# A change to a kernel

A Trainium2 kernel in raw Bass. Each change is traced through the code before it is run; then its result is given, and at the end why.

## The inputs

From the reference program:

~~~python
kernel_name = 'mk_seq_preln_d2_jaxref_r8_fc35a2'
~~~

The reference program's inputs, by name, type and shape:

~~~text
L0_attn_x: float32 [16, 256, 256]
L0_attn_wq: float32 [256, 256]
L0_attn_wk: float32 [256, 256]
L0_attn_wv: float32 [256, 256]
L0_attn_wo: float32 [256, 256]
L0_ffn_w_gate_up: float32 [2048, 256]
L0_ffn_w_down: float32 [256, 1024]
L1_attn_Wq: float32 [256, 256]
L1_attn_bq: float32 [256]
L1_attn_Wk: float32 [256, 64]
L1_attn_bk: float32 [64]
L1_attn_Wv: float32 [256, 64]
L1_attn_bv: float32 [64]
L1_attn_Wo: float32 [64, 256]
L1_attn_bo: float32 [256]
L1_ffn_Wg: float32 [8, 256]
L1_ffn_W1: float32 [8, 176, 256]
L1_ffn_W2: float32 [8, 176, 256]
L1_ffn_W3: float32 [8, 256, 176]
~~~

## The kernel

This version passes the check below. Parts that the changes do not touch are left out, as marked.

~~~python
from contextlib import ExitStack
import numpy as np
import concourse.bass as bass
from concourse import mybir
F32 = mybir.dt.float32
F32R = mybir.dt.float32r
BF16 = mybir.dt.bfloat16
ALU = mybir.AluOpType
ACT = mybir.ActivationFunctionType
AX = mybir.AxisListType
P = 128
NSEQ, T, E = 16, 256, 256
NT = T // P
NC = E // P
# ... lines 15 to 20 left out
NB = 8
BT = 4
BN = BT * P
W0 = 3 * E
# ... lines 25 to 27 left out
def cols(start, size):
    return bass.ds(start, size)
class Names:
    pass
def live(seq):
    return not isinstance(seq, int) or 0 <= seq < NSEQ
# ... lines 34 to 53 left out
def build(nc, x_in, wqkv0, wo0, w_ff0, wq1, wkv1, bq1, bkv1, wo1, bo1, w_moe, w_gate,
          c_cos, c_sin, c_ident, c_mask, c_tri, c_sel, c_pick, out):
    ctx = ExitStack()
    with ctx:
# ... lines 58 to 62 left out
        wat_hi = sb("wat_hi", [P, NC * (W0 + E)], F32R)
        wat_lo = sb("wat_lo", [P, NC * (W0 + E)], F32R)
        wstage = sb("wstage", [P, WD_CHUNK])
        cos = sb("cos", [P, NT, HD])
        sin = sb("sin", [P, NT, HD])
        ident = sb("ident", [P, P])
        identb = sb("identb", [P, P], BF16)
        maskb = sb("maskb", [P, 4, P], BF16)
        half = sb("minus_half", [P, BT])
        bias = sb("bias_rows", [64, 2 * E], F32R)
        ones = sb("ones_rows", [64, P], F32R)
        wg_hi = sb("wg_hi", [P, NC * NEXP], F32R)
        wg_lo = sb("wg_lo", [P, NC * NEXP], F32R)
        tri = sb("tri", [P, NEXP, NEXP])
        mv = sb("mv", [P, BT, 2])
        st = sb("st", [P, BT, 6])
        rs = sb("rs", [P, 2, BT])
        nmr = sb("nmr", [P, BT])
        ps = [ctx.enter_context(nc.psum_tensor(f"bank{i}", [P, 512], F32)) for i in range(8)]
        setup = Names()
        setup.tick = ctx.enter_context(nc.semaphore("su_tick"))
        setup.x_first = ctx.enter_context(nc.semaphore("su_x_first"))
        setup.x_rest = ctx.enter_context(nc.semaphore("su_x_rest"))
# ... lines 86 to 91 stand in the diff
        setup.raw1 = ctx.enter_context(nc.semaphore("su_raw1"))
        setup.sum1 = ctx.enter_context(nc.semaphore("su_sum1"))
        setup.hi1 = ctx.enter_context(nc.semaphore("su_hi1"))
        setup.lo1 = ctx.enter_context(nc.semaphore("su_lo1"))
        setup.wg = ctx.enter_context(nc.semaphore("su_wg"))
        phase = Names()
        phase.done = ctx.enter_context(nc.semaphore("ph_done"))
        wf = Names()
        wf.in0 = ctx.enter_context(nc.semaphore("wf_in0"))
        wf.hi0 = ctx.enter_context(nc.semaphore("wf_hi0"))
        wf.lo0 = ctx.enter_context(nc.semaphore("wf_lo0"))
        wf.in1 = ctx.enter_context(nc.semaphore("wf_in1"))
        wf.hi1 = ctx.enter_context(nc.semaphore("wf_hi1"))
        wf.lo1 = ctx.enter_context(nc.semaphore("wf_lo1"))
        dram = [nc.dram_tensor(f"scr{b}{p}", [2, 2 * P, T], F32, kind="Internal").ap() for b in range(2) for p in range(2)]
        dram_m = [nc.dram_tensor(f"scrm{p}", [16, 2, T], F32, kind="Internal").ap() for p in range(2)]
        def wqkv_at(w, layer, c, c0, n):
            base = c * W0 if layer == 0 else c * E
            return w[:, base + c0:base + c0 + n]
        def wo_at(w, layer, c):
            base = NC * W0 + c * E if layer == 0 else NC * E
# ... lines 113 to 116 left out
        def plain(eng):
            eng.sem_inc(setup.tick, 1)
        def attention(L, region, block_no):
# ... lines 120 to 126 left out
            S.xn = ctx.enter_context(nc.semaphore(f"a{L}_xn"))
# ... lines 128 to 162 left out
            S.xr = ctx.enter_context(nc.semaphore(f"a{L}_xr"))
            xn = R.xn[L]
# ... lines 165 to 169 left out
            def pe_xT(pe, s, bank):
                pe.wait_ge(S.xn, s * 2 + 2)
                for c in range(NC):
                    for j in range(NT):
                        mm = pe.transpose(ps[bank][:, c * T + j * P:c * T + (j + 1) * P],
                                          xn[:, j, c * P:(c + 1) * P], ident[:, :])
                mm.then_inc(S.xT_ps, 1)
            def pe_proj(pe, s, p, bank, c0, n, signal):
                pe.wait_ge(S.xT_lo, s + 1)
                for j in range(NT):
# ... lines 180 to 182 left out
                    for c in range(NC):
                        xs = [t[:, p, c * T + j * P:c * T + (j + 1) * P] for t in (R.xT_hi, R.xT_lo)]
                        ws = [wqkv_at(w, L, c, c0, n) for w in (wat_hi, wat_lo)]
# ... lines 186 to 194 left out
            def pe_rows(pe, s, p, u):
# ... lines 196 to 201 left out
                if not (isinstance(s, int) and U * s + u < 2):
                    pe.wait_ge(S.mx, s * U + (u - 1))
                if kind == "A":
# ... lines 205 to 207 left out
                    for i, h in enumerate(heads):
# ... lines 209 to 211 left out
                else:
# ... lines 213 to 215 left out
                    for i, h in enumerate(heads):
# ... lines 217 to 225 left out
            def pe_main(pe, s, p, u):
# ... lines 227 to 232 left out
                if not (isinstance(s, int) and U * s + u < 2):
                    pe.wait_ge(S.ex, s * U + (u - 1))
                for i, h in enumerate(heads):
                    b, sl = A.stack(h)
                    if kind == "A":
                        o, keys, queries = ps[bank][:, i * T:(i + 1) * T], slice(0, P), slice(0, T)
                    else:
                        o, keys, queries = ps[bank][:, i * P:(i + 1) * P], slice(P, T), slice(P, T)
# ... lines 241 to 245 left out
            def pe_av(pe, s, p, g):
# ... lines 247 to 250 left out
                if g % 2 == 0 and not (isinstance(s, int) and A.OE * s + g // 2 < 1):
# ... lines 252 to 261 left out
            def pe_oN(pe, s, bank, tiles):
                pe.wait_ge(S.o_sb, s * A.OE + A.OE)
                for n, j in enumerate(tiles):
# ... lines 265 to 268 left out
            def pe_oT(pe, s, bank):
                pe.wait_ge(S.on_sb, s * 2 + 2)
                plain(pe)
# ... lines 272 to 277 left out
            def pe_out(pe, s, bank):
                pe.wait_ge(S.oT_lo, s + 1)
                w, nch = min(QC, P), max(1, QC // P)
                for j in range(NT):
# ... lines 282 to 284 left out
                    for c in range(nch):
                        xs = [t[0:w, c * T + j * P:c * T + (j + 1) * P] for t in (R.oT_hi, R.oT_lo)]
                        mm = split_mm(pe, o, xs, [wo_at(t, L, c) for t in (wat_hi, wat_lo)],
                                      start=(c == 0 and L == 0), stop=(c == nch - 1))
                mm.then_inc(S.o_ps, 1)
            def pe_step0(pe, t, p):
# ... lines 291 to 317 left out
                def proj_v():
                    if live(t + 1):
                        if live(t - 2):
                            pe.wait_ge(S.xr, t - 1)
# ... lines 322 to 331 left out
                def oN():
                    if live(t - 1):
                        if live(t + 1):
                            pe.wait_ge(S.v_sb, t + 2)
                        elif live(t - 2):
                            pe.wait_ge(S.xr, t - 1)
# ... lines 338 to 361 left out
            def pe_step1(pe, t, p):
# ... lines 363 to 377 left out
                if live(t - 1):
                    if live(t - 2):
                        pe.wait_ge(S.xr, t - 1)
# ... lines 381 to 400 left out
            def act_xn(act, s):
# ... lines 402 to 406 left out
                for j in range(NT):
                    nc.scalar.activation(xn[:, j:j + 1, :], x[:, cols(2 * s + j, 1), :], ACT.Identity,
                                         bias=nmr[:, j:j + 1], scale=rs[:, 1, j:j + 1]).then_inc(S.xn, 1)
            def act_xT(act, s, p, bank):
# ... lines 411 to 413 left out
                nc.scalar.copy(R.xT_hi[:, p, :], ps[bank][:, :]).then_inc(S.xT_hi, 1)
            def act_v(act, s, p, bank):
# ... lines 416 to 418 left out
                nc.scalar.copy(R.v[:, p, :, 0:H, 0:HD], ps[bank][:, :]
                               .rearrange("p (j h d) -> p j h d", j=NT, h=H)).then_inc(S.v_sb, 1)
            def act_hold(act, s, p, bank):
# ... lines 422 to 425 left out
                nc.scalar.copy(R.hold[:, p, :].rearrange("p (j n) -> p j n", j=NT), src).then_inc(S.hold, 1)
            def act_v_from_hold(act, s, p):
# ... lines 428 to 430 left out
                nc.scalar.copy(R.v[:, p, :, 0:H, 0:HD], R.hold[:, p, :]
                               .rearrange("p (j h d) -> p j h d", j=NT, h=H)).then_inc(S.v_sb, 1)
            def act_qkT(act, s, b, bank):
# ... lines 434 to 437 left out
                nc.scalar.copy(R.split[:, b, 0, 0:n], ps[bank][:, 0:n]).then_inc(S.qkT_hi, 1)
            def act_m(act, s, bank):
                act.wait_ge(S.m_ps, s + 1)
                if live(s - 1) and L == 0:
                    act.wait_ge(S.m_out, (s - 1) * 16 + 16)
                if live(s - 1) and L == 1:
                    act.wait_ge(S.main_ps, s * U)
                nc.scalar.copy(m_rows(0), ps[bank][0:H, 0:T]).then_inc(S.m_hi, 1)
            def act_exp(act, s, p, u):
# ... lines 447 to 449 left out
                if u % 3 == 0 and not (isinstance(s, int) and NG * s + g < 2):
# ... lines 451 to 459 left out
            def act_o(act, s, e):
# ... lines 461 to 464 left out
                nc.scalar.copy(R.o[:, n * e:n * (e + 1), :], ps[4][:, 0:n * T]
                               .rearrange("p (g q) -> p g q", g=n)).then_inc(S.o_sb, 1)
            def act_oT(act, s, bank):
# ... lines 468 to 471 left out
                nc.scalar.copy(R.oT_hi[0:w, 0:n], ps[bank][0:w, 0:n]).then_inc(S.oT_hi, 1)
            def act_step0(act, t, p):
# ... lines 474 to 503 left out
                exp(3, 2)
                if live(t):
                    act_o(act, t, 0)
                if live(t + 1):
                    act_m(act, t + 1, 7)
            def act_step1(act, t, p):
                q = 1 - p
                if live(t + 2):
                    act_qkT(act, t + 2, 0, 7)
                if live(t):
                    act_exp(act, t, p, 0)
                    act_exp(act, t, p, 1)
                if live(t + 3):
                    act_xT(act, t + 3, q, 5)
                if live(t):
                    act_exp(act, t, p, 2)
                if live(t + 4):
                    act_xn(act, t + 4)
                if live(t + 3):
# ... lines 523 to 532 stand in the diff
                if L == 0:
                    if isinstance(s, int) and s < 2:
                        dve.wait_ge(setup.x_first, 16)
                    else:
                        dve.wait_ge(setup.x_rest, 16)
                if live(s - 1):
                    dve.wait_ge(S.ln_mv, s * 2)
                for j in range(NT):
                    nc.vector.bn_stats(st[:, j, :], x[:, cols(2 * s + j, 1), :].rearrange("p a e -> p (a e)"))\
                        .then_inc(S.ln_st, 1)
                dve.wait_ge(S.ln_st, s * 2 + 2)
                if live(s - 1):
                    dve.wait_ge(S.ln_rs, (s - 1) * 4 + 4)
                plain(dve)
                for j in range(NT):
                    nc.vector.bn_aggr(mv[:, j, :], st[:, j, :]).then_inc(S.ln_mv, 1)
            def v_xT(dve, s, p, bank):
                dve.wait_ge(S.xT_hi, s + 1)
                nc.vector.tensor_tensor(R.xT_lo[:, p, :], ps[bank][:, :], R.xT_hi[:, p, :].bitcast(F32),
                                        ALU.subtract).then_inc(S.xT_lo, 1)
# ... lines 553 to 573 left out
            def v_qkT(dve, s, b, bank):
                dve.wait_ge(S.qkT_hi, s * A.RB + b + 1)
                n = A.NCH * T
                nc.vector.tensor_tensor(R.split[:, b, 1, 0:n], ps[bank][:, 0:n],
                                        R.split[:, b, 0, 0:n].bitcast(F32),
                                        ALU.subtract).then_inc(S.qkT_lo, 1)
            def v_max(dve, s, p, u):
                g, kind, heads = A.unit(u)
                bank = (U * p + u) % 2
                dve.wait_ge(S.rows_ps, s * U + u + 1)
                if u == 0:
                    if live(s - 2):
                        dve.wait_ge(S.m_ps, s - 1)
                j, n = (1, 2) if kind == "A" else (0, 4)
                nc.vector.tensor_reduce(R.negm[:, p, j, heads[0]:heads[0] + n],
                                        ps[bank][:, :].rearrange("p (h k) -> p h k", h=n),
                                        axis=AX.X, op=ALU.max, negate=True).then_inc(S.mx, 1)
            def v_m(dve, s, bank):
                dve.wait_ge(S.m_hi, s + 1)
                nc.vector.tensor_tensor(m_rows(1), ps[bank][0:H, 0:T], m_rows(0).bitcast(F32),
                                        ALU.subtract).then_inc(S.m_lo, 1)
            def v_on(dve, s, bank, tiles):
                dve.wait_ge(S.oN_ps, s * (2 // len(tiles)) + tiles[0] + 1)
# ... lines 597 to 600 left out
                for n, j in enumerate(tiles):
# ... lines 602 to 604 left out
                for n, j in enumerate(tiles):
# ... lines 606 to 610 left out
            def v_oT(dve, s, bank):
                dve.wait_ge(S.oT_hi, s + 1)
                w, n = min(QC, P), max(1, QC // P) * T
                nc.vector.tensor_tensor(R.oT_lo[0:w, 0:n], ps[bank][0:w, 0:n],
                                        R.oT_hi[0:w, 0:n].bitcast(F32), ALU.subtract).then_inc(S.oT_lo, 1)
            def v_res(dve, s, bank):
                dve.wait_ge(S.o_ps, s + 1)
                xs = x[:, cols(2 * s, 2), :]
                nc.vector.tensor_tensor(xs, ps[bank][:, :].rearrange("p (j e) -> p j e", j=NT), xs,
                                        ALU.add).then_inc(S.xr, 1)
            def v_step0(dve, t, p):
                q = 1 - p
                def maximum(g, i):
                    if live(t + 1):
                        v_max(dve, t + 1, q, 3 * g + i)
# ... lines 626 to 649 left out
                maximum(3, 0)
                if live(t + 3):
                    v_xT(dve, t + 3, q, 5)
                maximum(3, 1)
                if live(t - 1):
                    v_oT(dve, t - 1, 6)
                maximum(3, 2)
                if live(t + 1):
                    v_m(dve, t + 1, 7)
            def v_step1(dve, t, p):
                q = 1 - p
                if live(t + 2):
                    v_qkT(dve, t + 2, 0, 7)
                if live(t + 4):
                    v_ln(dve, t + 4)
                if live(t + 3):
                    v_xT(dve, t + 3, q, 5)
                if live(t - 1):
                    v_on(dve, t - 1, 6, [0, 1])
# ... lines 669 to 678 stand in the diff
                    v_m(dve, t + 1, 7)
                if live(t - 1):
                    v_res(dve, t - 1, 6)
            def p_ln(pool, s):
                pool.wait_ge(S.ln_mv, s * 2 + 2)
                if live(s - 1):
                    pool.wait_ge(S.xn, (s - 1) * 2 + 2)
                plain(pool)
                nc.gpsimd.tensor_scalar(rs[:, 0, 0:NT], mv[:, 0:NT, 1], EPS, None, ALU.add).then_inc(S.ln_rs, 1)
                pool.wait_ge(S.ln_rs, s * 4 + 1)
                nc.gpsimd.tensor_tensor(rs[:, 1, 0:NT], rs[:, 0, 0:NT], half[:, 0:NT], ALU.pow).then_inc(S.ln_rs, 1)
                pool.wait_ge(S.ln_rs, s * 4 + 2)
                plain(pool)
                for j in range(NT):
                    nc.gpsimd.tensor_scalar(nmr[:, j:j + 1], mv[:, j, 0:1], rs[:, 1, j:j + 1], -1.0,
                                            ALU.mult, ALU.mult).then_inc(S.ln_rs, 1)
            def p_rope(pool, s, b):
                pool.wait_ge(S.rope_t, s * (3 * A.RB) + 3 * (b + 1))
                nc.gpsimd.tensor_tensor(R.rot[:, b, :, 0:A.RC], R.rot[:, b, :, 0:A.RC],
                                        R.rot2[:, b, :, 0:A.RC], ALU.add).then_inc(S.r_ok, 1)
            def p_causal(pool, s, p, g):
# ... lines 700 to 702 left out
                plain(pool)
# ... lines 704 to 706 left out
            def p_weights(pool, n):
                chunk = WB_CHUNK if L == 0 else WD_CHUNK
                w_in, w_hi, w_lo = (wf.in0, wf.hi0, wf.lo0) if L == 0 else (wf.in1, wf.hi1, wf.lo1)
                pool.wait_ge(w_in, n * 16 + 16)
                hi, lo = (w[:, cols(n * chunk, chunk)] for w in (wff_hi, wff_lo))
                nc.gpsimd.tensor_copy(hi, wstage[:, 0:chunk]).then_inc(w_hi, 1)
                pool.wait_ge(w_hi, n + 1)
                nc.gpsimd.tensor_tensor(lo, wstage[:, 0:chunk], hi.bitcast(F32), ALU.subtract).then_inc(w_lo, 1)
# ... lines 715 to 740 left out
            def sp_weights(sp, n):
                chunk = WB_CHUNK if L == 0 else WD_CHUNK
                src, w_in, w_lo = (w_ff0, wf.in0, wf.lo0) if L == 0 else (w_moe, wf.in1, wf.lo1)
                if live(n - 1):
                    sp.wait_ge(w_lo, n)
                sp.dma_start(wstage[:, 0:chunk], src[:, cols(n * chunk, chunk)]).then_inc(w_in, 16)
# ... lines 747 to 753 left out
            def sp_half(sp, s, hf, p):
                done = S.half1 if hf else S.half0
                for stack, srcs, lay in ((R.Q, scrq, (0, 1, 0)), (R.K, scrk, (0, 0, 1))):
# ... lines 757 to 759 left out
                    for i, r in enumerate(lay):
# ... lines 761 to 800 left out
        def first_ln(eng, engine, old, new):
# ... lines 802 to 805 left out
            if engine == "pool":
                eng.wait_ge(old["ln"].xn, old["ln_tiles"])
                new["p_ln"](eng, 0)
        def run_attention(eng, layer, engine, following, t0=None):
# ... lines 810 to 821 left out
        def feed_forward(L, region):
            R = region
            NM = (INTER0 if L == 0 else INTER1) // P
            W1 = 2 * NM * P
            moe = L == 1
# ... lines 827 to 830 left out
            S.xn = ctx.enter_context(nc.semaphore(f"f{L}_xn"))
# ... lines 832 to 837 left out
            S.hh = ctx.enter_context(nc.semaphore(f"f{L}_hh"))
# ... lines 839 to 842 left out
            S.xr = ctx.enter_context(nc.semaphore(f"f{L}_xr"))
            S.stored = ctx.enter_context(nc.semaphore(f"f{L}_stored"))
            S.sc_ps = ctx.enter_context(nc.semaphore(f"f{L}_sc_ps"))
            S.gate = ctx.enter_context(nc.semaphore(f"f{L}_gate"))
            S.tanh = ctx.enter_context(nc.semaphore(f"f{L}_tanh"))
            S.w_ok = ctx.enter_context(nc.semaphore(f"f{L}_w_ok"))
            S.wT_ps = ctx.enter_context(nc.semaphore(f"f{L}_wT_ps"))
            S.wT_hi = ctx.enter_context(nc.semaphore(f"f{L}_wT_hi"))
            S.wT_lo = ctx.enter_context(nc.semaphore(f"f{L}_wT_lo"))
            S.wb_ps = ctx.enter_context(nc.semaphore(f"f{L}_wb_ps"))
            HH = 2 if moe else 1
            def last_user(n, m, depth):
                if m >= depth:
                    return n * NM + m - depth + 1
                return n * NM + 1 - NM + max(k for k in range(NM) if k % depth == m % depth)
            def used_before(n, m, depth):
                return not isinstance(n, int) or last_user(n, m, depth) > 0
            def w_up(w, c, col):
                return w[:, c * W1 + col:c * W1 + col + P]
            def w_down(w, m):
                return w[:, NC * W1 + m * E:NC * W1 + (m + 1) * E]
            def blk_live(n):
# ... lines 865 to 871 stand in the diff
                        pe.wait_ge(S.xT_lo, n * NC)
# ... lines 873 to 878 stand in the diff
                pe.wait_ge(S.xT_lo, n * NC + NC)
                for j in range(BT):
                    o = ps[6][:, j * NEXP:(j + 1) * NEXP]
                    for c in range(NC):
                        hi, lo = (t[:, p, c, j * P:(j + 1) * P] for t in (R.xF_hi, R.xF_lo))
                        gh, gl = (w[:, c * NEXP:(c + 1) * NEXP] for w in (wg_hi, wg_lo))
                        pe.matmul(o, hi, gh, start=(c == 0), stop=False)
                        pe.matmul(o, hi, gl, start=False, stop=False)
                        mm = pe.matmul(o, lo, gh, start=False, stop=(c == NC - 1))
                mm.then_inc(S.sc_ps, 1)
            def pe_wT(pe, n):
                pe.wait_ge(S.w_ok, n + 1)
                for j in range(BT):
                    mm = pe.transpose(ps[6][0:NEXP, j * P:(j + 1) * P], R.wexp[:, j, :], ident[:, :])
                mm.then_inc(S.wT_ps, 1)
            def act_xn(act, n):
                act.wait_ge(S.ln_rs, n * (BT + 2) + BT + 2)
                if blk_live(n - 1):
                    act.wait_ge(S.xT_ps, (n - 1) * NC + NC)
                for j in range(BT):
                    nc.scalar.activation(R.xnF[:, j:j + 1, :], x[:, cols(BT * n + j, 1), :], ACT.Identity,
                                         bias=nmr[:, j:j + 1], scale=rs[:, 1, j:j + 1]).then_inc(S.xn, 1)
            def act_xT(act, n, p, c):
                act.wait_ge(S.xT_ps, n * NC + c + 1)
                if c == 0 and blk_live(n - 2):
                    act.wait_ge(S.u_ps, (n - 2) * NM + NM)
                nc.scalar.copy(R.xF_hi[:, p, c, :], ps[6][:, :]).then_inc(S.xT_hi, 1)
            def act_wT(act, n, p):
                act.wait_ge(S.wT_ps, n + 1)
                if blk_live(n - 2):
                    act.wait_ge(S.wb_ps, (n - 2) * NM + NM)
                nc.scalar.copy(R.wT[0:NEXP, p, :], ps[6][0:NEXP, :]).then_inc(S.wT_hi, 1)
            def v_ln(dve, n):
                for j in range(BT):
                    nc.vector.bn_stats(st[:, j, :], x[:, cols(BT * n + j, 1), :].rearrange("p a e -> p (a e)"))\
                        .then_inc(S.ln_st, 1)
                dve.wait_ge(S.ln_st, n * BT + BT)
                if blk_live(n - 1):
                    dve.wait_ge(S.ln_rs, (n - 1) * (BT + 2) + BT + 2)
                plain(dve)
                for j in range(BT):
                    nc.vector.bn_aggr(mv[:, j, :], st[:, j, :]).then_inc(S.ln_mv, 1)
            def v_xT(dve, n, p, c):
                dve.wait_ge(S.xT_hi, n * NC + c + 1)
                nc.vector.tensor_tensor(R.xF_lo[:, p, c, :], ps[6][:, :], R.xF_hi[:, p, c, :].bitcast(F32),
                                        ALU.subtract).then_inc(S.xT_lo, 1)
            NGATE = 9
            def v_rank(dve, n):
                dve.wait_ge(S.sc_ps, n + 1)
                sc = R.sc[:, :, :]
                nc.vector.tensor_copy(sc, ps[6][:, 0:BT * NEXP].rearrange("p (j e) -> p j e", j=BT))\
                    .then_inc(S.gate, 1)
                dve.wait_ge(S.gate, n * NGATE + 1)
                for j in range(BT):
# ... lines 933 to 938 left out
                tri_b = tri[:, :, :].rearrange("p e f -> p (e f)").rearrange("p (o n) -> p o n", o=1)\
                    .to_broadcast([P, BT, NEXP * NEXP])
# ... lines 941 to 945 left out
            def v_select(dve, n):
# ... lines 947 to 953 left out
                if blk_live(n - 1):
# ... lines 955 to 960 left out
                mid_b = R.mid[:, :].rearrange("p (j o) -> p j o", o=1).to_broadcast([P, BT, NEXP])
                nc.vector.tensor_tensor(R.tz[:, :, :], R.sc[:, :, :], mid_b, ALU.subtract).then_inc(S.gate, 1)
            def v_weights(dve, n):
                dve.wait_ge(S.tanh, n + 1)
                if blk_live(n - 1):
# ... lines 966 to 969 left out
            def act_tanh(act, n):
                act.wait_ge(S.gate, n * NGATE + NGATE)
                if blk_live(n - 1):
                    act.wait_ge(S.w_ok, n)
                nc.scalar.activation(R.th[:, :, :], R.tz[:, :, :], ACT.Tanh).then_inc(S.tanh, 1)
            def v_wT(dve, n, p):
                dve.wait_ge(S.wT_hi, n + 1)
                nc.vector.tensor_tensor(R.wT[32:32 + NEXP, p, :], ps[6][0:NEXP, :],
                                        R.wT[0:NEXP, p, :].bitcast(F32), ALU.subtract).then_inc(S.wT_lo, 1)
            def p_ln(pool, n):
                k = BT + 2
                pool.wait_ge(S.ln_mv, n * BT + BT)
                if blk_live(n - 1):
                    pool.wait_ge(S.xn, (n - 1) * BT + BT)
                plain(pool)
                nc.gpsimd.tensor_scalar(rs[:, 0, :], mv[:, :, 1], EPS, None, ALU.add).then_inc(S.ln_rs, 1)
                pool.wait_ge(S.ln_rs, n * k + 1)
                nc.gpsimd.tensor_tensor(rs[:, 1, :], rs[:, 0, :], half[:, :], ALU.pow).then_inc(S.ln_rs, 1)
                pool.wait_ge(S.ln_rs, n * k + 2)
                plain(pool)
                for j in range(BT):
                    nc.gpsimd.tensor_scalar(nmr[:, j:j + 1], mv[:, j, 0:1], rs[:, 1, j:j + 1], -1.0,
                                            ALU.mult, ALU.mult).then_inc(S.ln_rs, 1)
            def turn(p, m):
                return (p * NM + m) % 2
            def banks(p, m):
                b = 2 * turn(p, m)
                return ps[b], ps[b + 1]
# ... lines 998 to 1005 stand in the diff
                for o, off, signal in ((g_bank, 0, S.g_ps), (u_bank, NM * P, S.u_ps)):
                    for c in range(NC):
                        wh, wl = (w_up(w, c, off + m * P) for w in (wff_hi, wff_lo))
                        xh, xl = R.xF_hi[:, p, c, :], R.xF_lo[:, p, c, :]
                        pe.matmul(o[:, :], wh, xh, start=(c == 0), stop=False)
# ... lines 1011 to 1021 stand in the diff
                    act.wait_ge(S.hh, (n * NM + m - 1) * HH)
                nc.scalar.activation(R.sg[:, turn(p, m), :], banks(p, m)[0][:, :], ACT.Silu).then_inc(S.silu, 1)
            def act_hi(act, n, p, m):
                act.wait_ge(S.hh, n * (NM * HH) + HH * (m + 1))
                if used_before(n, m, 4):
                    act.wait_ge(S.dn, last_user(n, m, 4))
                nc.scalar.copy(R.h_hi[:, m % 4, :], R.hf[:, turn(p, m), :]).then_inc(S.h_hi, 1)
            def v_h(dve, n, p, m):
                dve.wait_ge(S.u_ps, n * NM + m + 1)
                dve.wait_ge(S.silu, n * NM + m + 1)
                if not (isinstance(n, int) and n * NM + m < 2):
                    dve.wait_ge(S.h_lo, (n * NM + m - 1))
                h = R.hf[:, turn(p, m), :]
                nc.vector.tensor_tensor(h, banks(p, m)[1][:, :], R.sg[:, turn(p, m), :], ALU.mult).then_inc(S.hh, 1)
                if moe:
                    dve.wait_ge(S.wb_ps, n * NM + m + 1)
                    dve.wait_ge(S.hh, n * (NM * HH) + HH * m + 1)
                    nc.vector.tensor_tensor(h, ps[7][:, :], h, ALU.mult).then_inc(S.hh, 1)
            def v_lo(dve, n, p, m):
                dve.wait_ge(S.h_hi, n * NM + m + 1)
                nc.vector.tensor_tensor(R.h_lo[:, m % 4, :], R.hf[:, turn(p, m), :], R.h_hi[:, m % 4, :].bitcast(F32),
                                        ALU.subtract).then_inc(S.h_lo, 1)
            LAG = 2
            def pe_step(pe, n, p):
# ... lines 1046 to 1051 stand in the diff
                    elif blk_live(n):
                        pe_down(pe, n, m - LAG)
                    if blk_live(n + 1) and m in (PREP, PREP + 1):
                        pe_xT(pe, n + 1, m - PREP)
                    if moe and blk_live(n + 1):
                        if m == PREP + 2:
                            pe_scores(pe, n + 1, 1 - p)
                        if m == PREP + 5:
                            pe_wT(pe, n + 1)
                    if not blk_live(n) and m == LAG - 1:
                        break
            def pe_down(pe, n, m):
                pe.wait_ge(S.h_lo, n * NM + m + 1)
                if m == 0:
                    if blk_live(n - 1):
                        pe.wait_ge(S.xr, (n - 1) * 2 + 2)
                b = m % 4
                order = [0, 2, 1, 3]
                for j in order:
# ... lines 1071 to 1075 left out
                    mm = pe.matmul(o, lo, w_down(wff_hi, m), start=False, stop=(m == NM - 1 and j % 2 == 1),
# ... lines 1077 to 1079 left out
            def act_step(act, n, p):
                if not blk_live(n):
                    return
                for m in range(NM):
                    act_silu(act, n, p, m)
                    act_hi(act, n, p, m)
                    if blk_live(n + 1):
# ... lines 1087 to 1090 left out
                        if moe and m == PREP + 4:
                            act_tanh(act, n + 1)
                        if moe and m == PREP + 5:
                            act_wT(act, n + 1, 1 - p)
            def v_step(dve, n, p):
                for m in range(NM):
                    if blk_live(n):
                        v_h(dve, n, p, m)
                        v_lo(dve, n, p, m)
                    if blk_live(n + 1) and blk_live(n):
# ... lines 1101 to 1104 left out
                        if moe and m == PREP + 2:
                            v_rank(dve, n + 1)
                        if moe and m == PREP + 3:
                            v_select(dve, n + 1)
                        if moe and m == PREP + 4:
                            v_weights(dve, n + 1)
                        if moe and m == PREP + 5:
                            v_wT(dve, n + 1, 1 - p)
                    if m == LAG - 1 and blk_live(n - 1):
                        v_res(dve, n - 1)
                    if not blk_live(n) and m == LAG - 1:
                        break
            def v_res(dve, n):
                dve.wait_ge(S.dn, n * NM + NM)
                for r in range(2):
                    xs = x[:, cols(BT * n + 2 * r, 2), :]
                    nc.vector.tensor_tensor(xs, ps[4 + r][:, :].rearrange("p (j e) -> p j e", j=2), xs,
                                            ALU.add).then_inc(S.xr, 1)
            def p_step(pool, n, p):
                if blk_live(n + 1) and blk_live(n):
# ... lines 1125 to 1135 stand in the diff
                    v_xT(eng, 0, 0, 1)
                    if moe:
                        eng.wait_ge(setup.wg, 16)
                        nc.vector.tensor_copy(R.sel[:, :, :], R.selraw[:, :, :])
                        nc.vector.memset(R.wT[:, :, :].bitcast(F32), 0.0)
                        eng.drain().then_inc(setup.wg, 1)
                        v_rank(eng, 0)
                        v_select(eng, 0)
                        v_weights(eng, 0)
                        v_wT(eng, 0, 0)
                elif engine == "act":
                    act_xn(eng, 0)
                    act_xT(eng, 0, 0, 0)
                    act_xT(eng, 0, 0, 1)
                    if moe:
                        eng.wait_ge(setup.wg, 17)
                        act_tanh(eng, 0)
                        act_wT(eng, 0, 0)
                elif engine == "pe":
                    pe_xT(eng, 0, 0)
# ... lines 1156 to 1163 stand in the diff
        def run_feed_forward(eng, F, engine, following=None, between=None):
            step = F[engine]
            F["first"](engine, eng)
            step(eng, 0, 0)
            if between:
                between(eng, 0)
            step(eng, 1, 1)
            if between:
                between(eng, 1)
            with eng.Fori(1, NB // 2 - 1) as i:
                step(eng, i * 2, 0)
                step(eng, i * 2 + 1, 1)
            if between:
                between(eng, 2)
            step(eng, NB - 2, 0)
            step(eng, NB - 1, 1)
            if following:
                first_ln(eng, engine, F, following)
            step(eng, NB, 0)
# ... lines 1183 to 1185 left out
        RA = Names()
# ... lines 1187 to 1202 left out
        RA.xn, RA.on = (RA.rot2[:, 0], RA.rot[:, 1]), RA.rot2[:, 1]
# ... lines 1204 to 1208 left out
        RF = Names()
        RF.xnF = rf("xnF", [P, BT, E])
# ... lines 1211 to 1216 left out
        RF.sel = rf("sel", [64, INTER1 // P, P], F32R)
        RF.wT = rf("wT", [64, 2, BN], F32R)
        RF.selraw = rf("selraw", [64, INTER1 // P, P])
        RF.sc = rf("sc", [P, BT, NEXP])
        RF.gt = rf("gt", [P, BT, NEXP, NEXP])
        RF.eq = rf("eq", [P, BT, NEXP, NEXP])
        RF.rank = rf("rank", [P, BT, NEXP])
        RF.halfsel = rf("halfsel", [P, BT, NEXP])
        RF.tz = rf("tz", [P, BT, NEXP])
        RF.th = rf("th", [P, BT, NEXP])
        RF.mid = rf("mid", [P, BT])
        RF.wexp = rf("wexp", [P, BT, NEXP])
# ... lines 1229 to 1231 left out
        F1 = feed_forward(1, RF)
        raw0 = RA.v[:, :, :, :, :].rearrange("p a j h d -> p (a j h d)")
        NW0 = NC * (W0 + E)
# ... lines 1235 to 1241 left out
        def prepare_layer1(dve, part):
            if part == 0:
# ... lines 1244 to 1259 left out
            elif part == 1:
                dve.wait_ge(setup.sum1, 4)
                nc.vector.tensor_copy(wat_hi[:, 0:NQ1], sum1[:, :])
                nc.vector.tensor_copy(wat_hi[0:64, NQ1:NQ1 + E], rawo[0:64, 0:E])
# ... lines 1264 to 1268 left out
            elif part == 2:
                dve.wait_ge(setup.lo1, 1)
                nc.vector.tensor_tensor(wat_lo[:, 0:NQ1], sum1[:, :], wat_hi[:, 0:NQ1].bitcast(F32), ALU.subtract)
                nc.vector.tensor_tensor(wat_lo[0:64, NQ1:NQ1 + E], rawo[0:64, 0:E],
                                        wat_hi[0:64, NQ1:NQ1 + E].bitcast(F32), ALU.subtract)
                nc.vector.tensor_tensor(wg_lo[:, :], rawg[:, 0:NC * NEXP], wg_hi[:, :].bitcast(F32), ALU.subtract)
                nc.vector.tensor_tensor(bias[32:64, :], sumb[32:64, :], bias[32:64, :].bitcast(F32), ALU.subtract)
                dve.drain().then_inc(setup.lo1, 3)
        def ones_beside_v(pool, part):
            if part < 2:
                return
            pool.wait_ge(setup.lo1, 4)
            nc.gpsimd.memset(RA.v[:, :, :, :, HD:2 * HD], 1.0)
            pool.drain().then_inc(setup.hi1, 1)
        block = ctx.enter_context(nc.Block())
        @block.sync
        def _(sp):
            x_v = x_in.rearrange("b (j p) e -> p (b j) e", p=P)
            sp.dma_start(x[:, 0:2 * NT, :], x_v[:, 0:2 * NT, :]).then_inc(setup.x_first, 16)
            for dst, src in ((cos, c_cos), (sin, c_sin)):
                sp.dma_start(dst[:, :, :], src).then_inc(setup.const, 16)
            sp.dma_start(ident[:, :], c_ident).then_inc(setup.const, 16)
            sp.dma_start(tri[:, :, :], c_tri).then_inc(setup.const, 16)
            sp.dma_start(wstage[:, 0:P], c_mask).then_inc(setup.const, 16)
# ... lines 1293 to 1299 stand in the diff
            run_attention(sp, A0, "sp", F0)
            end_of_phase(sp, 1)
            sp.dma_start(rawm[:, 0:2 * E].rearrange("p (c n) -> p c n", c=NC),
                         wq1.rearrange("(c p) n -> p c n", p=P)).then_inc(setup.raw1, 16)
            sp.dma_start(rawm[:, 2 * E:2 * E + 2 * P].rearrange("p (c n) -> p c n", c=NC),
                         wkv1.rearrange("(c p) n -> p c n", p=P)).then_inc(setup.raw1, 16)
            sp.dma_start(rawo[0:64, 0:E], wo1).then_inc(setup.raw1, 16)
            sp.dma_start(rawg[:, 0:NC * NEXP].rearrange("p (c n) -> p c n", c=NC),
                         w_gate.rearrange("(c p) n -> p c n", p=P)).then_inc(setup.raw1, 16)
            sp.dma_start(pickraw, c_pick).then_inc(setup.raw1, 16)
            sp.wait_ge(setup.sum1, 2)
            for row in (0, 32):
                sp.dma_start(rawo[row:row + 1, E:2 * E], bq1).then_inc(setup.raw1, 16)
                sp.dma_start(rawo[row:row + 1, 2 * E:2 * E + P], bkv1).then_inc(setup.raw1, 16)
                sp.dma_start(rawo[row:row + 1, 3 * E:4 * E], bo1).then_inc(setup.raw1, 16)
            run_feed_forward(sp, F0, "sp", A1)
            end_of_phase(sp, 2)
            run_attention(sp, A1, "sp", F1)
# ... lines 1318 to 1324 stand in the diff
            nc.gpsimd.memset(half[:, :], -0.5).then_inc(setup.k_ones, 1)
            for n, b in enumerate((32, 96)):
                pool.wait_ge(setup.k_ones, n + 1)
# ... lines 1328 to 1334 stand in the diff
            run_attention(pool, A0, "pool", F0, t0=-2)
            end_of_phase(pool, 1)
            run_feed_forward(pool, F0, "pool", A1, ones_beside_v)
            end_of_phase(pool, 2)
            run_attention(pool, A1, "pool", F1, t0=1 - A1["ahead"])
            end_of_phase(pool, 3)
            run_feed_forward(pool, F1, "pool")
            end_of_phase(pool, 4)
# ... lines 1343 to 1350 stand in the diff
            run_feed_forward(act, F0, "act", A1)
            end_of_phase(act, 2)
            act.wait_ge(setup.hi1, 2)
            run_attention(act, A1, "act", F1)
            end_of_phase(act, 3)
            run_feed_forward(act, F1, "act")
            end_of_phase(act, 4)
        @block.vector
        def _(dve):
            dve.wait_ge(setup.const, 80)
            nc.vector.tensor_copy(identb[:, :], ident[:, :]).then_inc(setup.const_cp, 1)
            nc.vector.tensor_copy(maskb[:, :, :], wstage[:, 0:P].rearrange("p (o n) -> p o n", o=1)
# ... lines 1363 to 1371 stand in the diff
            nc.vector.memset(RA.mT.bitcast(F32), 0.0)
            dve.drain().then_inc(setup.sum1, 1)
            run_feed_forward(dve, F0, "dve", A1, prepare_layer1)
            end_of_phase(dve, 2)
            run_attention(dve, A1, "dve", F1, t0=1 - A1["ahead"])
            end_of_phase(dve, 3)
            run_feed_forward(dve, F1, "dve")
            end_of_phase(dve, 4)
        @block.tensor
# ... lines 1381 to 1387 stand in the diff
            end_of_phase(pe, 2)
            pe.wait_ge(setup.lo1, 4)
            run_attention(pe, A1, "pe", F1)
            end_of_phase(pe, 3)
            run_feed_forward(pe, F1, "pe")
            end_of_phase(pe, 4)
def constants():
    f = np.float32
    inv = (f(1.0) / np.power(f(10000.0), np.arange(0, HD, 2, dtype=f) / f(HD))).astype(f)
    ang = (np.arange(T, dtype=f)[:, None] * inv[None, :]).astype(f)
    c, s = np.cos(ang).astype(f), np.sin(ang).astype(f)
    cos = np.concatenate([c, c], 1).reshape(NT, P, HD).transpose(1, 0, 2)
    sin = np.concatenate([-s, s], 1).reshape(NT, P, HD).transpose(1, 0, 2)
    ident = np.eye(P, dtype=f)
    mask = np.where(np.arange(P)[None, :] > np.arange(P)[:, None], f(MASK), f(0.0)).astype(f)
    tri = np.broadcast_to(np.tril(np.ones((NEXP, NEXP), f), -1), (P, NEXP, NEXP))
    sel = np.zeros((64, INTER1), f)
    for e in range(NEXP):
        sel[e, e * HID:(e + 1) * HID] = 1.0
        sel[32 + e, e * HID:(e + 1) * HID] = 1.0
    sel = sel.reshape(64, INTER1 // P, P)
# ... lines 1409 to 1411 left out
    return {k: np.ascontiguousarray(v) for k, v in
            dict(c_cos=cos, c_sin=sin, c_ident=ident, c_mask=mask, c_tri=tri, c_sel=sel, c_pick=pick).items()}
def kernel(**inputs):
# ... lines 1415 to 1426 left out
    arrays = dict(
        x_in=i["L0_attn_x"],
        wqkv0=np.concatenate([i["L0_attn_wq"], i["L0_attn_wk"], i["L0_attn_wv"]], 1),
        wo0=i["L0_attn_wo"],
# ... lines 1431 to 1449 left out
~~~

## The check

Each version is built for the chip and then run in the instruction-level simulator with its race detector on. The run must end, and the outputs must be finite and agree with the reference within bounds. A version can fail by a data race, a semaphore race, a deadlock, NaN or inf, wrong values, a read of memory that it has not written, or a refusal by the build. The simulator fills memory that was never written with NaN and refuses most reads of bytes that still belong to an earlier tile.

## Change 1, to the kernel above

~~~diff
--- before.py
+++ after.py
@@ -86,6 +86,7 @@
         setup.w_raw = ctx.enter_context(nc.semaphore("su_w_raw"))
         setup.w_hi = ctx.enter_context(nc.semaphore("su_w_hi"))
         setup.k_ones = ctx.enter_context(nc.semaphore("su_k_ones"))
+        setup.wo_raw = ctx.enter_context(nc.semaphore("su_wo_raw"))
         setup.w_lo = ctx.enter_context(nc.semaphore("su_w_lo"))
         setup.const = ctx.enter_context(nc.semaphore("su_const"))
         setup.const_cp = ctx.enter_context(nc.semaphore("su_const_cp"))
@@ -523,10 +524,10 @@
                     act_hold(act, t + 3, q, 5)
                 if live(t - 1):
                     act_oT(act, t - 1, 6)
+                if live(t + 1):
+                    act_m(act, t + 1, 7)
                 if live(t):
                     act_o(act, t, 0)
-                if live(t + 1):
-                    act_m(act, t + 1, 7)
                 if live(t + 2):
                     act_v_from_hold(act, t + 2, p)
             def v_ln(dve, s):
@@ -669,10 +670,9 @@
                 if live(t + 1):
                     v_max(dve, t + 1, q, 0)
                     v_max(dve, t + 1, q, 1)
+                    v_max(dve, t + 1, q, 2)
                 if live(t + 3):
                     v_rope(dve, t + 3, 0, 5)
-                if live(t + 1):
-                    v_max(dve, t + 1, q, 2)
                 if live(t - 1):
                     v_oT(dve, t - 1, 6)
                 if live(t + 1):
@@ -865,7 +865,6 @@
                 return not isinstance(n, int) or 0 <= n < NB
             def pe_xT(pe, n, c):
                 if c == 0:
-                    pe.wait_ge(S.xn, n * BT + BT)
                     if blk_live(n - 1) and moe:
                         pe.wait_ge(S.wT_lo, n)
                     if blk_live(n - 1) and not moe:
@@ -873,6 +872,9 @@
                 else:
                     pe.wait_ge(S.xT_lo, n * NC + c)
                 for j in range(BT):
+                    if c == 0:
+                        pe.wait_ge(S.xn, n * BT + j + 1)
+                        plain(pe)
                     mm = pe.transpose(ps[6][:, j * P:(j + 1) * P], R.xnF[:, j, c * P:(c + 1) * P], ident[:, :])
                 mm.then_inc(S.xT_ps, 1)
             def pe_scores(pe, n, p):
@@ -998,8 +1000,6 @@
             def pe_up(pe, n, p, m):
                 if m == 0:
                     pe.wait_ge(S.xT_lo, n * NC + NC)
-                    if moe:
-                        pe.wait_ge(S.wT_lo, n + 1)
                 if not (isinstance(n, int) and n * NM + m < 2):
                     pe.wait_ge(S.hh, (n * NM + m - 1) * HH)
                 g_bank, u_bank = banks(p, m)
@@ -1011,11 +1011,13 @@
                         pe.matmul(o[:, :], wh, xl, start=False, stop=False)
                         mm = pe.matmul(o[:, :], wl, xh, start=False, stop=(c == NC - 1))
                     mm.then_inc(signal, 1)
-                if moe:
-                    if not (isinstance(n, int) and n * NM + m < 1):
-                        pe.wait_ge(S.hh, (n * NM + m) * HH)
-                    pe.matmul(ps[7][:, :], R.sel[:, m, :], R.wT[:, p, :], start=True, stop=True)\
-                        .then_inc(S.wb_ps, 1)
+            def pe_w(pe, n, p, m):
+                if m == 0:
+                    pe.wait_ge(S.wT_lo, n + 1)
+                if not (isinstance(n, int) and n * NM + m < 1):
+                    pe.wait_ge(S.hh, (n * NM + m) * HH)
+                pe.matmul(ps[7][:, :], R.sel[:, m, :], R.wT[:, p, :], start=True, stop=True)\
+                    .then_inc(S.wb_ps, 1)
             def act_silu(act, n, p, m):
                 act.wait_ge(S.g_ps, n * NM + m + 1)
                 if not (isinstance(n, int) and n * NM + m < 2):
@@ -1046,6 +1048,11 @@
                 for m in range(NM):
                     if blk_live(n):
                         pe_up(pe, n, p, m)
+                        if moe and m == 0 and isinstance(n, int) and n == 0:
+                            pe_wT(pe, 0)
+                            pe.wait_ge(setup.wg, 17)
+                        if moe:
+                            pe_w(pe, n, p, m)
                     if m < LAG:
                         if blk_live(n - 1):
                             pe_down(pe, n - 1, NM - LAG + m)
@@ -1125,11 +1132,11 @@
                     p_ln(pool, n + 1)
             def sp_step(sp, n, p):
                 if moe and blk_live(n - 1):
-                    if blk_live(n - 1):
-                        sp.wait_ge(S.xr, (n - 1) * 2 + 2)
                     dst = out.rearrange("b (j p) e -> p (b j) e", p=P)
-                    sp.dma_start(dst[:, cols(BT * (n - 1), BT), :], x[:, cols(BT * (n - 1), BT), :])\
-                        .then_inc(S.stored, 16)
+                    for r in range(2):
+                        sp.wait_ge(S.xr, (n - 1) * 2 + r + 1)
+                        tiles = cols(BT * (n - 1) + 2 * r, 2)
+                        sp.dma_start(dst[:, tiles, :], x[:, tiles, :]).then_inc(S.stored, 16)
             def prep_first(engine, eng):
                 if engine == "dve":
                     v_xT(eng, 0, 0, 0)
@@ -1156,8 +1163,6 @@
                     pe_xT(eng, 0, 1)
                     if moe:
                         pe_scores(eng, 0, 0)
-                        pe_wT(eng, 0)
-                        eng.wait_ge(setup.wg, 17)
             return dict(pe=pe_step, act=act_step, dve=v_step, pool=p_step, sp=sp_step, first=prep_first,
                         ln=S, ln_tiles=NB * BT, ln_smalls=NB * (BT + 2), v_ln=v_ln, p_ln=p_ln,
                         stored=S.stored)
@@ -1293,7 +1298,7 @@
             sp.dma_start(raw0[:, 0:NC * W0].rearrange("p (c n) -> p c n", c=NC),
                          wqkv0.rearrange("(c p) n -> p c n", p=P)).then_inc(setup.w_raw, 16)
             sp.dma_start(raw0[:, NC * W0:NW0].rearrange("p (c n) -> p c n", c=NC),
-                         wo0.rearrange("(c p) n -> p c n", p=P)).then_inc(setup.w_raw, 16)
+                         wo0.rearrange("(c p) n -> p c n", p=P)).then_inc(setup.wo_raw, 16)
             sp.dma_start(x[:, 2 * NT:, :], x_v[:, 2 * NT:, :]).then_inc(setup.x_rest, 16)
             sp.wait_ge(setup.const_cp, 3)
             sp.wait_ge(setup.k_ones, 3)
@@ -1318,7 +1323,7 @@
             end_of_phase(sp, 3)
             sp.dma_start(RF.selraw[:, :, :], c_sel).then_inc(setup.wg, 16)
             run_feed_forward(sp, F1, "sp")
-            sp.wait_ge(F1["stored"], 16 * NB)
+            sp.wait_ge(F1["stored"], 16 * NB * 2)
             end_of_phase(sp, 4)
         @block.gpsimd
         def _(pool):
@@ -1328,7 +1333,7 @@
                 nc.gpsimd.memset(RA.K[b:b + 32, :, :, :].bitcast(F32), 1.0).then_inc(setup.k_ones, 1)
             pool.wait_ge(setup.k_ones, 3)
             A0["pool"](pool, -3, 1)
-            pool.wait_ge(setup.w_lo, 1)
+            pool.wait_ge(setup.w_lo, 2)
             nc.gpsimd.memset(RA.v[:, :, :, :, HD:2 * HD], 1.0)
             pool.drain().then_inc(setup.hi1, 1)
             pool.wait_ge(setup.const_cp, 3)
@@ -1343,8 +1348,9 @@
         @block.scalar
         def _(act):
             A0["act"](act, -3, 1)
-            act.wait_ge(setup.w_raw, 32)
-            nc.scalar.copy(wat_hi[:, 0:NW0], raw0[:, 0:NW0]).then_inc(setup.w_hi, 1)
+            for n, part in enumerate((slice(0, NC * W0), slice(NC * W0, NW0))):
+                act.wait_ge((setup.w_raw, setup.wo_raw)[n], 16)
+                nc.scalar.copy(wat_hi[:, part], raw0[:, part]).then_inc(setup.w_hi, 1)
             act.wait_ge(setup.hi1, 1)
             run_attention(act, A0, "act", F0, t0=-2)
             end_of_phase(act, 1)
@@ -1363,9 +1369,10 @@
                                   .to_broadcast([P, 4, P])).then_inc(setup.const_cp, 1)
             nc.vector.memset(ones[:, :].bitcast(F32), 1.0).then_inc(setup.const_cp, 1)
             A0["dve"](dve, -3, 1)
-            dve.wait_ge(setup.w_hi, 1)
-            nc.vector.tensor_tensor(wat_lo[:, 0:NW0], raw0[:, 0:NW0], wat_hi[:, 0:NW0].bitcast(F32),
-                                    ALU.subtract).then_inc(setup.w_lo, 1)
+            for n, part in enumerate((slice(0, NC * W0), slice(NC * W0, NW0))):
+                dve.wait_ge(setup.w_hi, n + 1)
+                nc.vector.tensor_tensor(wat_lo[:, part], raw0[:, part], wat_hi[:, part].bitcast(F32),
+                                        ALU.subtract).then_inc(setup.w_lo, 1)
             run_attention(dve, A0, "dve", F0, t0=-2)
             end_of_phase(dve, 1)
             nc.vector.memset(rawo[0:64, E:4 * E], 0.0).then_inc(setup.sum1, 1)
@@ -1381,7 +1388,7 @@
         def _(pe):
             pe.wait_ge(setup.const_cp, 3)
             A0["pe"](pe, -3, 1)
-            pe.wait_ge(setup.w_lo, 1)
+            pe.wait_ge(setup.w_lo, 2)
             run_attention(pe, A0, "pe", F0, t0=-2)
             end_of_phase(pe, 1)
             run_feed_forward(pe, F0, "pe", A1)
~~~

### Trace

1. The diff, in order.
 - Setup names: a new semaphore `setup.wo_raw`.
 - `act_step1`: `act_m(t+1, 7)` moves ahead of `act_o(t)`; bank 7, bank 4, `m_rows(0)`, `R.o`.
 - `v_step1`: `v_max(t+1, q, 2)` moves ahead of `v_rope(t+3, 0, 5)`; banks 0/1, bank 5, `R.negm`.
 - `pe_xT` (feed-forward): the whole-block `S.xn` wait becomes one per `j`, with a `plain(pe)`; `R.xnF`, bank 6.
 - `pe_up`: loses the `S.wT_lo` wait and the bank 7 matmul, which become `pe_w`.
 - `pe_step`: calls `pe_w`, and for block 0 calls `pe_wT(pe, 0)` and waits `setup.wg` 17.
 - `sp_step`: the store becomes two halves, each behind its own `S.xr` count.
 - `prep_first` on PE: loses `pe_wT` and the `wg` wait.
 - sync block: the `wo0` load signals `wo_raw`; the final `stored` wait doubles.
 - pool, scalar, vector, tensor blocks: the layer-0 weight split is done in two parts; `w_lo` waits go from 1 to 2.

2. Weight split. Does each part wait for the DMA that writes it? `raw0[:, 0:NC * W0]` is loaded with `w_raw` 16 and `raw0[:, NC * W0:NW0]` with `wo_raw` 16. ACT waits `(setup.w_raw, setup.wo_raw)[n]` for 16, so part 0 reads the first range and part 1 the second. Each semaphore counts one DMA, so 16 means all of that load has landed, as the Trainium skill's DMA page requires. Splitting also means no partial mixed count can satisfy a wait.

3. DVE waits `w_hi` 1 for part 0 and 2 for part 1. ACT raises it in part order from one strict FIFO engine. Each subtract reads its own range of `raw0` and `wat_hi`. `w_lo` reaches 2 after both. PE waits 2 before `run_attention`. The pool memset of `RA.v`, which overlays `raw0`, also waits 2, which follows both DVE reads and, through `w_hi`, both ACT reads. ACT's later writes to `RA.v` wait `hi1`, raised after that memset. No printed waiter keeps the old values 32 or 1. The ranges 0..NC*W0 and NC*W0..NW0 tile the old 0..NW0, so nothing in `wat_lo` is left unwritten.

4. Semaphore budget: the skill gives the 256 on the core, of which some are reserved. One is added; the printed names in `setup`, `wf` and `phase` are about 22, and the omitted creation blocks span about 40 lines per attention and about 27 per feed-forward, taken twice, so the total is near 160. It likely fits.

5. `pe_xT`, n=0, c=0: j=0 waits `S.xn` 1, j=3 waits 4. `act_xn` writes `R.xnF[:, j]` in j order with `.then_inc(S.xn, 1)` each. For n=3 the values are 13 to 16, and 16 is the old n*BT+BT. Each transpose reads only its own `j`. For c=1, all four counts were already met on the same queue. Can bank 6 be overwritten too early now? Its guards, `S.wT_lo >= n` for moe and `S.xT_lo >= n * NC` otherwise, stay ahead of the loop. For n=0 the code is entered after `end_of_phase(pe, ...)`, whose body is left out. `act_xn(n+1)` still waits for all of block n's `xT_ps`, so the overwrite of `xnF` is ordered.

6. `plain(pe)` increments `setup.tick` from PE. No printed line waits on `tick`, so mixed increments there meet no wait.

7. Moved `wT_lo` wait. What did it cover inside `pe_up`? The g and u matmuls read `wff_hi`, `wff_lo`, `xF_hi` and `xF_lo`, and write `ps[b]`, `ps[b+1]` with b 0 or 2. They still wait `xT_lo` n*NC+NC and `hh`. None touches `R.wT` or bank 7. The bank 7 matmul, in `pe_w`, waits `wT_lo` n+1 at m=0 and `hh` (n*NM+m)*HH, with the same `n * NM + m < 1` exemption. At n=0, m=1 it waits `hh` 2, both DVE products of m=0, the second being the reader of `ps[7]`. At n=1, m=0 it waits NM*2. This is the old order, closed.

8. Block 0 start, the cycle question. PE: `pe_xT` twice, `pe_scores`, then `pe_up(0,0,0)`, then `pe_wT(0)`. `pe_up` needs only `xT_lo` 2, which DVE raises in `prep_first` before it waits for scores; the `hh` wait is skipped for 0. DVE then runs rank, select and weights. `v_weights` waits `tanh`; ACT's `act_tanh` needs `wg` 17, of which 16 come from SP's `c_sel` load and 1 from DVE, and `gate` 9 from DVE. `w_ok` 1 then releases `pe_wT`, `act_wT` follows on `wT_ps` 1, and `v_wT` raises `wT_lo` 1, releasing `pe_w`. No link needs `act_silu` or `v_h`, which come later on ACT and DVE. The chain ends.

9. Is bank 6 safe there? `pe_up` writes banks 0 and 1 only. `pe_wT` writes bank 6 after `w_ok`, which follows DVE's `tensor_copy` of the scores out of bank 6. `R.sel` and the memset of `R.wT` are behind `wg` 17, awaited before the first `pe_w`. The next `pe_xT(1,0)` still waits `wT_lo` 1. In the `Fori` loop n is not an int, so `isinstance(n, int) and n == 0` is false, and `pe_wT` for later blocks stays at `PREP + 5`. Exactly one `pe_wT` per block.

10. Stores. `v_res(n)` writes tiles BT*n+2r, 2 for r=0, 1 and raises `xr` each time. `sp_step(n)` waits `(n-1)*2+r+1`: for n=1, 1 then 2; for n=8, 15 then 16. The tiles are `BT*(n-1)+2r`, 2, exactly the half that is finished. `stored` collects two DMAs of 16 per block, 8 blocks: 256, equal to `16 * NB * 2`. Only the total is awaited, so concurrent DMAs on one semaphore are harmless. `sp` takes step NB, so the last block is stored.

11. `act_m` before `act_o` in step 1. `act_m(t+1)` waits `m_ps` t+2 and, where L is 1, `main_ps` (t+1)*U. The mains of t need the exps of t, already issued on ACT. Could PE need `o_sb` of t before producing m of t+1? The printed waits on `o_sb` are `pe_oN(s)`, called for t-1, and `pe_av`, which waits for an earlier output, so neither needs `act_o(t)`. The PE order in `pe_step1` is left out. Data: `act_o` reads bank 4, `act_m` reads bank 7, so no operand is shared.

12. `v_max` 2 before `v_rope`. `v_max` waits `rows_ps` for unit 2 of t+1. PE's `pe_rows` for it waits `mx` of unit 0, already issued on DVE. The remaining question is whether PE puts a bank 5 reuse that waits on the rope of t+3 ahead of those rows. `act_hold(t+3, q, 5)` shows that bank 5 is refilled within this step, so such a wait exists somewhere. Lines 363 to 400 are partly left out, so that order cannot be read; the printed lines show no cycle. Memory: `v_max` writes `R.negm` and reads banks 0/1, rope reads bank 5, so no race arises from the swap.

13. Weighing. The riskiest data access is `pe_w` of block 0 reading `R.sel` and `R.wT`; it closes with `pe.wait_ge(setup.wg, 17)` and `pe.wait_ge(S.wT_lo, n + 1)` ahead of the matmul. The early per-`j` transposes close with the in-order `S.xn` counts. The one thing not closed is a possible wait cycle between DVE and PE over step 12, which would be a deadlock. Nothing printed shows it, so the forecast is a pass.

Verdict before the run: it passes the check (chance of passing: 77 in 100).

### Result

The version passed the check.

## Why change 1 passed

A near version failed with a semaphore race:

~~~text
SemaphoreRace: Activation (I-1447) waits for semaphore $103 su_w_raw >= 16, which can be met by SP (I-58) (incremented it to 16) and also by SP (I-59) (incremented it to 32): on hardware the wait may pass after either.
~~~

From that version to this one:

~~~diff
--- before.py
+++ after.py
@@ -87,4 +87,5 @@
         setup.w_hi = ctx.enter_context(nc.semaphore("su_w_hi"))
         setup.k_ones = ctx.enter_context(nc.semaphore("su_k_ones"))
+        setup.wo_raw = ctx.enter_context(nc.semaphore("su_wo_raw"))
         setup.w_lo = ctx.enter_context(nc.semaphore("su_w_lo"))
         setup.const = ctx.enter_context(nc.semaphore("su_const"))
@@ -1298,5 +1299,5 @@
                          wqkv0.rearrange("(c p) n -> p c n", p=P)).then_inc(setup.w_raw, 16)
             sp.dma_start(raw0[:, NC * W0:NW0].rearrange("p (c n) -> p c n", c=NC),
-                         wo0.rearrange("(c p) n -> p c n", p=P)).then_inc(setup.w_raw, 16)
+                         wo0.rearrange("(c p) n -> p c n", p=P)).then_inc(setup.wo_raw, 16)
             sp.dma_start(x[:, 2 * NT:, :], x_v[:, 2 * NT:, :]).then_inc(setup.x_rest, 16)
             sp.wait_ge(setup.const_cp, 3)
@@ -1349,5 +1350,5 @@
             A0["act"](act, -3, 1)
             for n, part in enumerate((slice(0, NC * W0), slice(NC * W0, NW0))):
-                act.wait_ge(setup.w_raw, 16 * (n + 1))
+                act.wait_ge((setup.w_raw, setup.wo_raw)[n], 16)
                 nc.scalar.copy(wat_hi[:, part], raw0[:, part]).then_inc(setup.w_hi, 1)
             act.wait_ge(setup.hi1, 1)
~~~

The easiest place to break was the split weight load. The change lets ACT start on `raw0[:, 0:NC * W0]` before `wo0` has landed, so its first wait must identify one DMA. `act.wait_ge((setup.w_raw, setup.wo_raw)[n], 16)` does that: `wqkv0` alone raises `setup.w_raw`, and `wo0` alone raises `setup.wo_raw`, each by 16.

The near version put both loads on `setup.w_raw` and waited `16 * (n + 1)`. Its message says the wait for 16 can be met by SP I-58 or by SP I-59. The sync block starts the `wqkv0` load and then the `wo0` load with no wait between them.

The deciding rule is in the message and in the Trainium skill's DMA page: DMAs from one queue need not complete in order, and when two in flight share a semaphore, an intermediate count does not show which bytes landed. On a chip ACT could then likely copy stale `raw0` bytes into `wat_hi` (not run). The kernel before the change also shared `w_raw`, but waited for 32, the full count of both loads.

The rest of the split holds by `w_hi` n + 1 and `w_lo` 2, raised in order by ACT and DVE.

The trace in hindsight. The forecast was right. Step 2 decided it: "Each semaphore counts one DMA", with the partial-count hazard named. Step 11 wrongly counts a wait on `o_sb` in `pe_av` among the printed ones, but only the `if` line is printed there, and the lines after it are left out. The call of `pe_oN` in `pe_step1` is not printed either. Recounted: `stored` 2 × 16 × 8 = 256, and `S.xn` 13 to 16 for n=3, agree. Step 4's total near 160 is an estimate over left-out lines; the build passed, so the count fits. Step 5 leaned on the unseen `end_of_phase`, and steps 11 and 12 on left-out PE lines in `pe_step1`. The pass settles the wait-cycle doubts of steps 11 and 12 for the simulated program. Step 13 ranked `pe_w` as the riskiest access, although the near version failed at the split of step 2.

To carry over. When one wait for several DMAs on a shared semaphore is split so that work starts after the first, check that each wait's count can be met by one set of DMAs only, for example by a semaphore per load.
